# A change to a kernel

A Trainium2 kernel in raw Bass. Each change is traced through the code before it is run; then its result is given, and at the end why.

## The inputs

From the reference program:

~~~python
kernel_name = 'mk_decoder_postln_d1_seqx_r8_446aa3'
~~~

The reference program's inputs, by name, type and shape:

~~~text
x: float32 [8, 256, 128]
ctx_1024: float32 [8, 512, 128]
mask_BxS2_bk0: bool [8, 512]
L0_attn_q_proj_weight: float32 [128, 128]
L0_attn_k_proj_weight: float32 [128, 128]
L0_attn_v_proj_weight: float32 [128, 128]
L0_attn_o_proj_weight: float32 [128, 128]
L0_xattn_g1: float32 [128]
L0_xattn_b1: float32 [128]
L0_xattn_g2: float32 [128]
L0_xattn_b2: float32 [128]
L0_xattn_Wq: float32 [128, 1024]
L0_xattn_Wkv: float32 [128, 2048]
L0_xattn_Wout: float32 [1024, 128]
L0_ffn_w_router: float32 [128, 8]
L0_ffn_w1: float32 [8, 128, 256]
L0_ffn_w3: float32 [8, 128, 256]
L0_ffn_w2: float32 [8, 256, 128]
L0_ffn_sw1: float32 [128, 256]
L0_ffn_sw3: float32 [128, 256]
L0_ffn_sw2: float32 [256, 128]
~~~

## The kernel

This version passes the check below. Parts that the changes do not touch are left out, as marked.

~~~python
from contextlib import ExitStack
import concourse.bass as bass
from concourse import mybir
ALU = mybir.AluOpType
ACT = mybir.ActivationFunctionType
AX = mybir.AxisListType
F32 = mybir.dt.float32
F32R = mybir.dt.float32r
U8 = mybir.dt.uint8
U32 = mybir.dt.uint32
P = 128
BANK = 512
SLOTS = 3
O_BANK = 2 * SLOTS
# ... lines 15 to 19 left out
    def __init__(self, batch, steps, jobs, start, previous, parity=0):
        self.batch, self.steps, self.parity = batch, steps, parity
        mine = [s for s in steps if s[0] in jobs]
        both = [(k, r - 1, i) for k, r, i in previous if k in jobs] + mine
        self.slot, self.before = {}, {}
# ... lines 25 to 28 left out
        self.count = len(mine)
    def moved(self, batch):
        w = Window(batch, self.steps, (), 0, (), self.parity)
        w.slot, w.before = self.slot, self.before
        return w
def plan_windows(batches, steps_of, jobs, unroll):
# ... lines 35 to 37 left out
    for b in range(-1, batches + 1):
        w = Window(b, kept(b), jobs, start, previous, parity=b % 2)
        windows.append(w)
        start, previous = start + w.count, w.steps
    first, last = windows[1], windows[batches]
    looped = windows[2:2 + unroll]
    assert (batches - 2) % unroll == 0 and (unroll * looped[0].count) % SLOTS == 0
    for n, w in enumerate(windows[2:batches]):
        assert w.slot == looped[n % unroll].slot and w.before == looped[n % unroll].before
    return windows[0], first, looped, last, windows[batches + 1]
def run_windows(engine, plan, batches, emit):
    prologue, first, looped, last, tail = plan
    emit(prologue)
    emit(first)
    with engine.Fori(0, (batches - 2) // len(looped)) as turn:
        for n, w in enumerate(looped):
            emit(w.moved(turn * len(looped) + 1 + n))
    emit(last)
    emit(tail)
def hold(dve, place):
    dve.memset(place, 0.0)
# ... lines 59 to 64 stand in the diff
    C = ctx.shape[1]
    T = S // P
    CT = C // P
    KT = CT + T
    KEYS = C + S
    SH = 16
    SD = D // SH
    SG = 4
    XH = 16
    XD = xwq.shape[1] // XH
    PAIRS = XH // 2
    INNER = XH * XD
    E, _, HID = w1.shape
    HB = HID // P
    NE = E + 1
    assert D == P and XD == 64 and SD == 8 and S == 2 * P and HB == 2
    top = ExitStack()
    def sem(name):
        return top.enter_context(nc.semaphore(name))
    def sb(stack, name, shape, dt=F32):
        return stack.enter_context(nc.sbuf_tensor(name, shape, dt))
    with top:
        ps = top.enter_context(nc.psum_tensor("ps", [P, 8, BANK], F32))
        def slot(s, n=2 * BANK, at=0):
            return ps[:, 2 * s:2 * s + 2, :].rearrange("p a b -> p (a b)")[:, at:at + n]
        ident = sb(top, "ident", [P, P])
# ... lines 91 to 97 left out
        gb = sb(top, "gb", [P, 4])
# ... lines 99 to 114 left out
        m.sw1, m.sw3, m.sw2, m.B, m.S, m.D = sw1, sw3, sw2, B, S, D
        m.T, m.C, m.CT, m.KT, m.KEYS, m.SH = T, C, CT, KT, KEYS, SH
        m.SD, m.SG, m.XH, m.XD, m.PAIRS, m.INNER = SD, SG, XH, XD, PAIRS, INNER
        m.E, m.NE, m.HID, m.HB, m.ident, m.ones = E, NE, HID, HB, ident, ones
        m.state, m.stats, m.mean, m.rstd, m.gb, m.w_rt = state, stats, mean, rstd, gb, w_rt
        m.ctx_all, m.keep_all, m.wk_hi, m.wk_lo, m.wv_hi, m.wv_lo = ctx_all, keep_all, wk_hi, wk_lo, wv_hi, wv_lo
        m.wq_hi, m.wq_lo, m.wout = wq_hi, wq_lo, wout
        self_attention(nc, sem, sb, ps, slot, m)
        normalize(nc, sem, "n1", B * T, state, stats, mean, rstd, var, tmp, T, CT, KT, whole=True, again=True)
        cross_attention(nc, sem, sb, ps, slot, m)
        normalize(nc, sem, "n2", B * T, state, stats, mean, rstd, var, tmp, T, CT, KT)
        cross.close()
        experts(nc, sem, sb, ps, slot, m)
        normalize(nc, sem, "n3", B * T, state, stats, mean, rstd, var, tmp, T, CT, KT, out=out)
def normalize(nc, sem, name, tiles, state, stats, mean, rstd, var, tmp, T, CT, KT,
# ... lines 130 to 134 left out
    rows = stats[:, :, :].rearrange("p (b k) s -> p b k s", k=KT)
# ... lines 136 to 140 left out
    with nc.Block() as block:
        @block.vector
        def _(dve):
            count = [0]
            def link(instruction):
                count[0] += 1
                instruction.then_inc(chain, 1)
                dve.wait_ge(chain, count[0])
# ... lines 149 to 172 left out
            for n, everything in enumerate(rounds):
                moments(everything)
                reciprocal_root(n + 1, everything)
                if n == 0:
# ... lines 177 to 181 left out
                    dve.wait_ge(chain, count[0])
# ... lines 183 to 202 left out
def self_attention(nc, sem, sb, ps, slot, m):
    B, S, D, T, C, CT, KT = m.B, m.S, m.D, m.T, m.C, m.CT, m.KT
    SH, SD, SG, XH, INNER = m.SH, m.SD, m.SG, m.XH, m.INNER
    ident, state, stats, gb = m.ident, m.state, m.stats, m.gb
    ctx_all, keep_all, wout, w_rt = m.ctx_all, m.keep_all, m.wout, m.w_rt
    SCALE = float(SD) ** -0.5
    HG = SH // SG
    QROWS = P // HG
    PV_COLS = 3 * P
    RING = 8
    mem = ExitStack()
# ... lines 214 to 219 left out
        sb(mem, n, [P, SG, 4, 32], F32R) for n in ("aq_hi", "aq_lo", "ak_hi", "ak_lo"))
# ... lines 221 to 230 left out
    k_parts = sb(mem, "k_parts", [P, SG, S], F32R)
    q_parts = sb(mem, "q_parts", [P, 2, S], F32R)
    q_head = sb(mem, "q_head", [P, 4, S], F32R)
    vals = sb(mem, "vals", [P, 2, T, SH, 32])
# ... lines 235 to 242 left out
    probs_t = sb(mem, "probs_t", [P, RING, PV_COLS])
# ... lines 244 to 255 left out
    full = {k: sem(f"a_{k}_full") for k in ("T", "KQ", "V", "S", "PT", "R", "OUT")}
# ... lines 257 to 259 left out
    v_ready = sem("a_v_ready")
    masked_ready = sem("a_masked_ready")
    exp_done = sem("a_exp_done")
    pt_act, pt_dve = sem("a_pt_act"), sem("a_pt_dve")
    rsum_ready = sem("a_rsum_ready")
    wide_ready = sem("a_wide_ready")
    rsum_t_ready = sem("a_rsum_t_ready")
    pv_done = sem("a_pv_done")
    heads_ready = sem("a_heads_ready")
    added = sem("a_added")
    measured = sem("a_measured")
    jobs = {"T", "KQ", "V", "S", "PT", "R", "OUT"}
    def taken(kind, batch, i):
        if kind == "PT":
            return (pt_dve if i % 2 else pt_act), batch * (SH // 2) + i // 2 + 1
        semaphore, per, extra = {
            "T": (x_ready, T, 1), "KQ": (kq_ready, 2 * SG, 2), "V": (v_ready, 1, 1),
# ... lines 277 to 307 stand in the diff
        @block.sync
        def _(sp):
            for i, w in enumerate((m.wq, m.wk, m.wv, m.wo)):
                sp.dma_start(raw[:, i, :], w).then_inc(loaded_w, 16)
            def emit(w):
                for kind, rel, i in w.steps:
                    if kind == "T" and i == 0:
                        b = w.batch + rel
                        wait(sp, added, (b - 1) * T)
                        wait(sp, loaded_x, 16 * b)
                        sp.dma_start(x_in[:, (w.parity + rel) % 2, :, :], x_rows[b]).then_inc(loaded_x, 16)
            run_windows(sp, plan, B, emit)
            sp.wait_ge(loaded_rest, 16 * 7)
        @block.gpsimd
        def _(pool):
            pool.memset(ident[:, :], 0.0).then_inc(consts, 1)
# ... lines 324 to 326 left out
            pool.affine_select(out=ident[:, :], in_=ident[:, :], compare_op=ALU.not_equal, fill=1.0,
# ... lines 328 to 330 left out
            dst = ((m.wk_lo[:, :], raw_kv[:, 0:INNER], m.wk_hi[:, :]),
                   (m.wv_lo[:, :], raw_kv[:, INNER:2 * INNER], m.wv_hi[:, :]))
            for i, (lo, whole, hi) in enumerate(dst):
                pool.wait_ge(cross_hi, i + 1)
                pool.tensor_tensor(lo, whole, hi.bitcast(F32), ALU.subtract).then_inc(cross_lo, 1)
            pool.wait_ge(cross_hi, 4)
            for r in range(2):
                pool.tensor_tensor(m.wq_lo[:, :, r, :], raw_q[:, :].rearrange("p (h c) -> p h c", h=XH),
# ... lines 339 to 345 stand in the diff
                        pool.tensor_tensor(rsum_wide[:, i % 2, :, :, :].rearrange("p t h c -> p (t h) c"),
                                           m.ones[:, :].rearrange("p (a c) -> p a c", c=32),
                                           src.broadcast_to([P, T * HG, 32]), ALU.mult).then_inc(wide_ready, 1)
            run_windows(pool, plan, B, emit)
        @block.scalar
        def _(act):
            for w_in, o in ((m.xwkv, raw_kv[:, :]), (m.xwq, raw_q[:, :])):
                act.dma_start(o, w_in).then_inc(loaded_kv, 16)
            for n, w_in in enumerate((m.g1, m.b1, m.g2, m.b2)):
                act.dma_start(gb[:, n:n + 1], w_in.rearrange("(p o) -> p o", o=1)).then_inc(loaded_rest, 16)
            act.dma_start(ctx_all[:, :, :], m.ctx.rearrange("b (j p) d -> p (b j) d", p=P)).then_inc(loaded_b, 16)
            act.dma_start(keep_all[:, :, :], m.mask.rearrange("b c -> (b c)").partition_broadcast(P)
                          .rearrange("p (b c) -> p b c", b=B)).then_inc(loaded_rest, 16)
# ... lines 359 to 361 left out
            nc.scalar.activation(m.wk_hi[:, :], raw_kv[:, 0:INNER], ACT.Copy).then_inc(cross_hi, 1)
            nc.scalar.activation(m.wv_hi[:, :], raw_kv[:, INNER:2 * INNER], ACT.Copy).then_inc(cross_hi, 1)
            for r in range(2):
                nc.scalar.activation(m.wq_hi[:, :, r, :], raw_q[:, :].rearrange("p (h c) -> p h c", h=XH),
                                     ACT.Copy).then_inc(cross_hi, 1)
            def emit(w):
                for kind, rel, i in w.steps:
                    b, par = w.batch + rel, (w.parity + rel) % 2
                    s = w.slot.get((kind, rel, i))
                    if kind == "T":
                        act.wait_ge(full["T"], b * T + i + 1)
                        nc.scalar.activation(xt_hi[:, par, i * P:(i + 1) * P], slot(s, P), ACT.Copy).then_inc(xh_done, 1)
                    if kind == "KQ":
                        act.wait_ge(full["KQ"], b * SG + i + 1)
                        wait(act, kq_ready, 2 * (b * SG + i))
                        nc.scalar.activation(round_kq[:, :, :], ps[:, 2 * s:2 * s + 2, 0:S], ACT.Copy).then_inc(round_done, 1)
                    if kind == "V":
                        act.wait_ge(full["V"], b + 1)
                        wait(act, pv_done, (b - 1) * SG)
                        nc.scalar.activation(vals[:, par, :, :, :].rearrange("p t h c -> p (t h c)"), slot(s),
                                             ACT.Copy).then_inc(v_ready, 1)
                    if kind == "EXP":
                        n = b * SH + i
                        g = i // HG
                        wait(act, pt_dve if i % 2 else pt_act, b * (SH // 2) + (i - 4 - i % 2) // 2 + 1)
                        wait(act, rsum_ready, b * SG + g - 1)
                        for j, (lo, hi) in enumerate(((0, P), (P, PV_COLS))):
                            act.wait_ge(masked_ready, T * n + j + 1)
                            nc.scalar.activation(probs[:, i % 4, lo:hi], masked[:, i % 2, lo:hi], ACT.Exp,
                                                 scale=-1.0, bias=low[:, i % 2, j:j + 1],
                                                 accum_out=sums[:, g % 2, j, i % HG:i % HG + 1]).then_inc(exp_done, 1)
                    if kind == "PT" and i % 2 == 0:
                        act.wait_ge(full["PT"], b * SH + i + 1)
                        wait(act, pv_done, b * SG + i // HG - 1)
                        nc.scalar.activation(probs_t[:, i % RING, :], slot(s, PV_COLS), ACT.Copy).then_inc(pt_act, 1)
                    if kind == "R":
                        act.wait_ge(full["R"], b * SG + i + 1)
                        wait(act, heads_ready, b * SG + i - 1)
                        nc.scalar.activation(rsum_t[:, i % 2, :], slot(s, S), ACT.Copy).then_inc(rsum_t_ready, 1)
            run_windows(act, plan, B, emit)
        @block.vector
        def _(dve):
            count = [0]
            def link(instruction):
                count[0] += 1
                instruction.then_inc(setup, 1)
                dve.wait_ge(setup, count[0])
# ... lines 409 to 424 left out
            link(dve.tensor_tensor(wt_lo[:, :, :], wt[:, :, :], wt_hi[:, :, :].bitcast(F32), ALU.subtract))
            for hi, lo, n in ((aq_hi, aq_lo, 0), (ak_hi, ak_lo, 1)):
                for g in range(SG):
                    for dst, src in ((hi, wt_hi[:, n, :].bitcast(F32)), (lo, wt_lo[:, n, :])):
                        dve.tensor_copy(dst[:, g, :, :],
                                        src[:, 32 * g:32 * g + 32].unsqueeze(1).broadcast_to([P, 4, 32]))
            dve.tensor_copy(av_hi[:, :, 0:SD], wt_hi[:, 2, :].bitcast(F32).rearrange("p (h c) -> p h c", h=SH))
            dve.tensor_copy(av_lo[:, :, 0:SD], wt_lo[:, 2, :].rearrange("p (h c) -> p h c", h=SH))
            dve.wait_ge(wt_full, 2)
            dve.tensor_copy(wo_t[:, :, :].rearrange("p g d -> p (g d)"), slot(1, SG * D)).then_inc(weights, 1)
            dve.wait_ge(loaded_b, 16)
            def emit(w):
                for kind, rel, i in w.steps:
                    b, par = w.batch + rel, (w.parity + rel) % 2
                    s = w.slot.get((kind, rel, i))
                    if kind == "T":
# ... lines 441 to 447 stand in the diff
                                                 op0=ALU.mult, op1=ALU.add).then_inc(kq_ready, 1)
                        dve.scalar_tensor_tensor(out=q_parts[:, i % 2, :], in0=round_kq[:, 1, :].bitcast(F32),
                                                 scalar=part[:, 1:2], in1=ps[:, 2 * s + 1, 0:S],
                                                 op0=ALU.mult, op1=ALU.add).then_inc(kq_ready, 1)
                    if kind == "QH":
                        g = i // HG
                        dve.wait_ge(kq_ready, 2 * (b * SG + g) + 2)
                        wait(dve, full["S"], b * SH + i - 3)
                        dve.tensor_scalar(q_head[:, i % 4, :], q_parts[:, g % 2, :].bitcast(F32),
                                          head_of[:, i % HG:i % HG + 1], None, ALU.mult).then_inc(qh_ready, 1)
                    if kind == "S":
                        n = b * SH + i
                        dve.wait_ge(consts, 5)
                        dve.wait_ge(full["S"], n + 1)
                        wait(dve, exp_done, T * (n - 1))
                        hold(dve, spare[:, i % 2:i % 2 + 1])
                        for j, (lo, hi) in enumerate(((0, P), (P, PV_COLS))):
                            dve.tensor_tensor_reduce(masked[:, i % 2, lo:hi], slot(s, hi - lo, j * S),
                                                     causal[:, S - (hi - lo):S], 1.0, 3e38, ALU.add, ALU.min,
                                                     low[:, i % 2, j:j + 1]).then_inc(masked_ready, 1)
                    if kind == "PT" and i % 2 == 1:
# ... lines 469 to 475 stand in the diff
                        dve.reciprocal(rsum[:, i % 2, :, :], sums[:, i % 2, :, :]).then_inc(rsum_ready, 1)
                    if kind == "NORM":
                        n = b * SG + i
                        dve.wait_ge(rsum_t_ready, n + 1)
                        dve.wait_ge(pv_done, n + 1)
                        wait(dve, full["OUT"], b * T)
                        dve.tensor_tensor(heads_t[:, i, :], ps[:, O_BANK + i % 2, 0:S], rsum_t[:, i % 2, :],
                                          ALU.mult).then_inc(heads_ready, 1)
                    if kind == "OUT":
                        dve.wait_ge(full["OUT"], b * T + i + 1)
                        dve.tensor_tensor(state[:, bass.ds(b * T + i, 1), :], slot(s, D).unsqueeze(1),
                                          x_in[:, par, i:i + 1, :], ALU.add).then_inc(added, 1)
                        if i == 0:
                            for j in range(CT):
                                last = dve.bn_stats(stats[:, bass.ds(b * KT + j, 1), :], ctx_all[:, bass.ds(b * CT + j, 1), :])
                        else:
                            dve.wait_ge(added, b * T + T)
                            for j in range(T):
                                last = dve.bn_stats(stats[:, bass.ds(b * KT + CT + j, 1), :], state[:, bass.ds(b * T + j, 1), :])
# ... lines 495 to 497 left out
        def _(pe):
# ... lines 499 to 509 left out
            def emit(w):
                for kind, rel, i in w.steps:
                    b, par = w.batch + rel, (w.parity + rel) % 2
                    s = w.slot.get((kind, rel, i))
                    if s is not None and w.before[kind, rel, i]:
                        k0, r0, i0 = w.before[kind, rel, i]
                        wait(pe, *taken(k0, w.batch + r0, i0))
                    if kind == "T":
                        if i == 0:
                            pe.wait_ge(loaded_x, 16 * (b + 1))
                        nc.tensor.transpose(slot(s, P), x_in[:, par, i, :], ident[:, :]).then_inc(full["T"], 1)
                    if kind == "KQ":
# ... lines 522 to 528 left out
                        last.then_inc(full["KQ"], 1)
                    if kind == "V":
# ... lines 531 to 538 left out
                        last.then_inc(full["V"], 1)
                    if kind == "S":
                        pe.wait_ge(qh_ready, b * SH + i + 1)
# ... lines 542 to 545 left out
                    if kind == "PT":
                        pe.wait_ge(exp_done, T * (b * SH + i + 1))
                        for j in range(3):
                            last = nc.tensor.transpose(slot(s, P, j * P), probs[:, i % 4, j * P:(j + 1) * P], ident[:, :])
                        last.then_inc(full["PT"], 1)
                    if kind == "PV":
                        n = b * SG + i
                        pe.wait_ge(pt_act, (n + 1) * HG // 2)
                        pe.wait_ge(pt_dve, (n + 1) * HG // 2)
                        pe.wait_ge(v_ready, b + 1)
                        wait(pe, heads_ready, n - 1)
# ... lines 557 to 563 left out
                        last.then_inc(pv_done, 1)
                    if kind == "R":
                        pe.wait_ge(wide_ready, b * SG + i + 1)
                        for j in range(T):
                            last = nc.tensor.transpose(slot(s, P, j * P),
                                                       rsum_wide[:, i % 2, j, :, :].rearrange("p h c -> p (h c)"), ident[:, :])
                        last.then_inc(full["R"], 1)
                    if kind == "OUT":
                        pe.wait_ge(heads_ready, SG * (b + 1))
                        for g in range(SG):
                            last = nc.tensor.matmul(slot(s, D), heads_t[:, g, i * P:(i + 1) * P], wo_t[:, g, :],
                                                    start=(g == 0), stop=(g == SG - 1))
                        last.then_inc(full["OUT"], 1)
            run_windows(pe, plan, B, emit)
    mem.close()
def cross_attention(nc, sem, sb, ps, slot, m):
    B, S, D, T, C, CT, KT, KEYS = m.B, m.S, m.D, m.T, m.C, m.CT, m.KT, m.KEYS
    XH, XD, PAIRS, INNER = m.XH, m.XD, m.PAIRS, m.INNER
    ident, state, stats, mean, rstd, gb = m.ident, m.state, m.stats, m.mean, m.rstd, m.gb
    UNITS = XH * T
    Q_SCALE = -float(XD) ** -0.5
    mem = ExitStack()
# ... lines 586 to 594 stand in the diff
    masked = sb(mem, "xmasked", [P, 2, KEYS])
    spare = sb(mem, "xspare", [P, 2])
    low = sb(mem, "xlow", [P, 2])
    probs = sb(mem, "xprobs", [P, 4, KEYS])
    sums = sb(mem, "xsums", [P, 4, 2, T])
# ... lines 600 to 606 stand in the diff
    normed_ready = sem("x_normed_ready")
# ... lines 608 to 613 stand in the diff
    masked_ready = sem("x_masked_ready")
    exp_done = sem("x_exp_done")
    pt_act, pt_dve = sem("x_pt_act"), sem("x_pt_dve")
    rsum_ready = sem("x_rsum_ready")
    wide_ready = sem("x_wide_ready")
    rsum_t_ready = sem("x_rsum_t_ready")
    pv_done = sem("x_pv_done")
    heads_ready = sem("x_heads_ready")
    added = sem("x_added")
    measured = sem("x_measured")
    jobs = {"T", "K", "Q", "V", "S", "PT", "R", "OUT"}
    def taken(kind, batch, i):
# ... lines 626 to 661 stand in the diff
        def _(pool):
# ... lines 663 to 674 stand in the diff
                                                      rsum[:, i % 2, :, j:j + 1].broadcast_to([P, 2, XD]), ALU.mult)
                        last.then_inc(wide_ready, 1)
            run_windows(pool, plan, B, emit)
        @block.scalar
        def _(act):
            def emit(w):
                for kind, rel, i in w.steps:
# ... lines 682 to 704 stand in the diff
                            wait(act, pt_dve, b * (UNITS // 2) + (i - 5) // 2 + 1)
                        act.wait_ge(masked_ready, n + 1)
                        nc.scalar.activation(probs[:, i % 4, :], masked[:, i % 2, :], ACT.Exp, scale=-1.0,
                                             bias=low[:, i % 2:i % 2 + 1],
# ... lines 709 to 716 stand in the diff
                        wait(act, heads_ready, b * PAIRS + i - 1)
                        nc.scalar.activation(rsum_t[:, i % 2, :], slot(s, S), ACT.Copy).then_inc(rsum_t_ready, 1)
            run_windows(act, plan, B, emit)
        @block.vector
        def _(dve):
            dve.memset(bar[:, :, C:KEYS], 0.0).then_inc(bar_zeroed, 1)
            def emit(w):
                for kind, rel, i in w.steps:
                    b, par = w.batch + rel, (w.parity + rel) % 2
                    s = w.slot.get((kind, rel, i))
                    if kind == "NORMED":
                        for j in range(KT):
                            src = (m.ctx_all[:, bass.ds(b * CT + j, 1), :] if j < CT
                                   else state[:, bass.ds(b * T + j - CT, 1), :])
                            last = dve.tensor_scalar(normed[:, j:j + 1, :], src, mean[:, bass.ds(b * KT + j, 1)],
                                                     rstd[:, bass.ds(b * KT + j, 1)], ALU.subtract, ALU.mult)
                        last.then_inc(normed_ready, 1)
                    if kind == "BAR":
# ... lines 735 to 751 stand in the diff
                                                 in0=slot(s, 2 * S), scalar=Q_SCALE,
                                                 in1=q_hi[:, i % 2, :, :].rearrange("p h t -> p (h t)").bitcast(F32),
                                                 op0=ALU.mult, op1=ALU.subtract).then_inc(q_ready, 1)
                    if kind == "S":
                        n = b * UNITS + i
                        dve.wait_ge(bar_zeroed, 1)
                        if i == 0:
                            dve.wait_ge(bar_ready, b + 1)
                        dve.wait_ge(full["S"], n + 1)
                        wait(dve, exp_done, n - 1)
                        hold(dve, spare[:, i % 2:i % 2 + 1])
                        dve.tensor_tensor_reduce(masked[:, i % 2, :], slot(s, KEYS), bar[:, par, :], 1.0, 3e38,
# ... lines 764 to 773 stand in the diff
                        dve.reciprocal(rsum[:, i % 2, :, :], sums[:, i % 4, :, :]).then_inc(rsum_ready, 1)
# ... lines 775 to 781 stand in the diff
                    if kind == "OUT":
                        dve.wait_ge(full["OUT"], b + 1)
                        tokens = state[:, bass.ds(b * T, T), :]
                        dve.tensor_tensor(tokens, slot(s, T * D).rearrange("p (t d) -> p t d", t=T), tokens,
                                          ALU.add).then_inc(added, 1)
                        dve.wait_ge(added, b + 1)
                        for j in range(T):
                            last = dve.bn_stats(stats[:, bass.ds(b * KT + CT + j, 1), :], state[:, bass.ds(b * T + j, 1), :])
                        last.then_inc(measured, 1)
            run_windows(dve, plan, B, emit)
        @block.tensor
        def _(pe):
            wk_hi, wk_lo, wv_hi, wv_lo = m.wk_hi, m.wk_lo, m.wv_hi, m.wv_lo
            def emit(w):
                for kind, rel, i in w.steps:
                    b, par = w.batch + rel, (w.parity + rel) % 2
                    s = w.slot.get((kind, rel, i))
                    if s is not None and w.before[kind, rel, i]:
                        k0, r0, i0 = w.before[kind, rel, i]
# ... lines 801 to 808 stand in the diff
                        wh, wl = (a[:, i * P:(i + 1) * P] for a in (wk_hi, wk_lo))
                        for lo, hi in ((0, C), (C, KEYS)):
                            o = slot(s, hi - lo, lo)
                            nc.tensor.matmul(o, wh, y_hi[:, par, lo:hi], start=True, stop=False)
                            nc.tensor.matmul(o, wh, y_lo[:, par, lo:hi], start=False, stop=False)
                            last = nc.tensor.matmul(o, wl, y_hi[:, par, lo:hi], start=False, stop=True)
                        last.then_inc(full["K"], 1)
                    if kind == "Q":
                        pe.wait_ge(y_split, b + 1)
                        for h in range(2):
                            o = slot(s, S, h * S)
                            wh, wl = (a[:, 2 * i + h, :, :].rearrange("p r c -> p (r c)") for a in (m.wq_hi, m.wq_lo))
                            nc.tensor.matmul(o, wh, y_hi[:, par, C:KEYS], start=True, stop=False)
                            nc.tensor.matmul(o, wh, y_lo[:, par, C:KEYS], start=False, stop=False)
                            last = nc.tensor.matmul(o, wl, y_hi[:, par, C:KEYS], start=False, stop=True)
# ... lines 824 to 832 stand in the diff
                        last.then_inc(full["V"], 1)
                    if kind == "S":
                        pair, h, t = i // 4, i // 2 % 2, i % 2
                        if i % 4 == 0:
                            pe.wait_ge(k_ready, 2 * (b * PAIRS + pair + 1))
                            pe.wait_ge(q_ready, b * PAIRS + pair + 1)
                        for lo, hi in ((0, C), (C, KEYS)):
                            for q, first in ((q_hi, True), (q_lo, False)):
                                last = nc.tensor.matmul(slot(s, hi - lo, lo), q[:, pair % 2, h, t * P:(t + 1) * P],
                                                        k_parts[:, pair % 2, h, lo:hi], start=first, stop=not first)
                        last.then_inc(full["S"], 1)
                    if kind == "PT":
                        pe.wait_ge(exp_done, b * UNITS + i + 1)
                        for j in range(KT):
# ... lines 847 to 864 stand in the diff
                        for j in range(T):
                            last = nc.tensor.transpose(slot(s, P, j * P),
                                                       rsum_wide[:, i % 2, j, :, :].rearrange("p h c -> p (h c)"), ident[:, :])
                        last.then_inc(full["R"], 1)
                    if kind == "OUT":
                        pe.wait_ge(heads_ready, PAIRS * (b + 1))
                        for t in range(T):
                            for pair in range(PAIRS):
                                last = nc.tensor.matmul(slot(s, D, t * D), heads_t[:, pair, t * P:(t + 1) * P],
                                                        m.wout[:, pair, :], start=(pair == 0), stop=(pair == PAIRS - 1))
                        last.then_inc(full["OUT"], 1)
            run_windows(pe, plan, B, emit)
    mem.close()
def experts(nc, sem, sb, ps, slot, m):
    B, S, D, T, CT, KT, E, NE, HID, HB = m.B, m.S, m.D, m.T, m.CT, m.KT, m.E, m.NE, m.HID, m.HB
    ident, state, stats, w_rt = m.ident, m.state, m.stats, m.w_rt
    TILES = B * T
    mem = ExitStack()
# ... lines 883 to 910 left out
    full = {k: sem(f"e_{k}_full") for k in ("H", "Y")}
# ... lines 912 to 921 left out
    steps = []
# ... lines 923 to 926 left out
    with nc.Block() as block:
# ... lines 928 to 936 left out
        def _(pool):
# ... lines 938 to 941 left out
            pool.tensor_tensor(up_lo[:, 1, :, :], w_up[:, 1, :, :], up_hi[:, 1, :, :].bitcast(F32),
                               ALU.subtract).then_inc(up_ready, 1)
        @block.scalar
        def _(act):
            for n in range(2):
                act.wait_ge(loaded[n], 32)
                nc.scalar.activation(up_hi[:, n, :, :], w_up[:, n, :, :], ACT.Copy).then_inc(up_hi_done, 1)
            for n in range(TILES // 8):
                act.wait_ge(xt_full, n + 1)
                nc.scalar.activation(xt[:, n * 8 * P:(n + 1) * 8 * P], slot(n), ACT.Copy).then_inc(xt_copied, 1)
            act.wait_ge(gap_ready, 1)
            nc.scalar.activation(gap[:, :], gap[:, :], ACT.Exp).then_inc(exp_gap, 1)
            def emit(w):
                for kind, rel, i in w.steps:
                    if kind == "H":
                        n, s = (w.batch + rel) * NE + i, w.slot[kind, rel, i]
                        act.wait_ge(full["H"], n + 1)
                        wait(act, hidden_ready, n - 2)
# ... lines 960 to 963 left out
        def _(dve):
            count = [0]
            def link(instruction):
                count[0] += 1
                instruction.then_inc(chain, 1)
                dve.wait_ge(chain, count[0])
            for n in range(TILES // 8):
                cols = slice(n * 8 * P, (n + 1) * 8 * P)
                dve.wait_ge(xt_copied, n + 1)
                dve.tensor_copy(xt_hi[:, cols], xt[:, cols]).then_inc(xh_done, 1)
                dve.wait_ge(xh_done, n + 1)
                dve.tensor_tensor(xt_lo[:, cols], xt[:, cols], xt_hi[:, cols].bitcast(F32), ALU.subtract).then_inc(x_ready, 1)
            dve.wait_ge(up_hi_done, 1)
            dve.tensor_tensor(up_lo[:, 0, :, :], w_up[:, 0, :, :], up_hi[:, 0, :, :].bitcast(F32),
                              ALU.subtract).then_inc(up_ready, 1)
# ... lines 979 to 993 left out
            dve.tensor_tensor(gap[:, :], best[:, 1, :], best[:, 0, :], ALU.subtract).then_inc(gap_ready, 1)
# ... lines 995 to 1003 left out
            def emit(w):
                for kind, rel, i in w.steps:
                    b, s = w.batch + rel, w.slot[kind, rel, i]
                    n = b * NE + i
                    if kind == "H":
                        dve.wait_ge(silu_done, n + 1)
                        wait(dve, full["Y"], n - 2)
                        dve.tensor_tensor(hidden[:, i % 3, :], slot(s, HB * S, BANK),
                                          silu[:, i % 3, :], ALU.mult).then_inc(hidden_ready, 1)
                    if kind == "Y":
                        dve.wait_ge(full["Y"], n + 1)
                        for j in range(T):
                            tokens = state[:, bass.ds(b * T + j, 1), :]
                            y = slot(s, D, j * D).unsqueeze(1)
                            wait(dve, summed, n * T + j - 1)
# ... lines 1019 to 1031 left out
        def _(pe):
# ... lines 1033 to 1045 left out
            def emit(w):
                for kind, rel, i in w.steps:
                    b, s = w.batch + rel, w.slot[kind, rel, i]
                    n = b * NE + i
                    if w.before[kind, rel, i]:
                        k0, r0, i0 = w.before[kind, rel, i]
                        wait(pe, *taken(k0, w.batch + r0, i0))
# ... lines 1053 to 1062 left out
                    if kind == "Y":
# ... lines 1064 to 1069 left out
                        last.then_inc(full["Y"], 1)
# ... lines 1071 to 1076 left out
def kernel(**inputs):
# ... lines 1078 to 1082 left out
    for name in INPUTS:
# ... lines 1084 to 1087 left out
        args.append(nc.dram_tensor(f"in_{name}", a.shape, mybir.dt.from_np(a.dtype), kind="ExternalInput").ap())
# ... lines 1089 to 1091 left out
~~~

## The check

Each version is built for the chip and then run in the instruction-level simulator with its race detector on. The run must end, and the outputs must be finite and agree with the reference within bounds. A version can fail by a data race, a semaphore race, a deadlock, NaN or inf, wrong values, a read of memory that it has not written, or a refusal by the build. The simulator fills memory that was never written with NaN and refuses most reads of bytes that still belong to an earlier tile. The race detector takes semaphore waits and drains, with what follows from them, as order. Queue order serves between TensorE's matmuls and transposes, except in the row-tile case below; on another engine it does not order a compute instruction's write after an earlier compute instruction's read, whatever the distance. It also counts as data races, when nothing orders them, two engines on one PSUM bank and 32-partition quadrant, reads included; two matmuls from different row tiles of one tiling mode into one bank and quadrant; and two Pool instructions in which different Q7 cores both read or both write the same 16 partitions, the cores being counted from each operand's start partition. A wait on an engine's compute instruction covers its earlier compute instructions. Most reads of SBUF or PSUM bytes last written under another tensor's name are refused, padding included.

## Change 1, to the kernel above

~~~diff
--- before.py
+++ after.py
@@ -59,6 +59,8 @@
 def wait(engine, semaphore, count):
     if not isinstance(count, int) or count > 0:
         engine.wait_ge(semaphore, count)
+def least(count, limit):
+    return min(count, limit) if isinstance(count, int) else count
 def decoder_layer(nc, x, ctx, mask, wq, wk, wv, wo, g1, b1, g2, b2, xwq, xwkv, xwout,
                   w_router, w1, w3, w2, sw1, sw3, sw2, out):
     B, S, D = x.shape
@@ -277,31 +279,30 @@
             "S": (masked_ready, SH * T, T), "R": (rsum_t_ready, SG, 1), "OUT": (added, T, 1)}[kind]
         return semaphore, batch * per + i * extra + extra
     steps = []
+    def late(kind, t, lag, per=1):
+        i = (t - lag) // per
+        n = SH // per
+        steps.append((kind, i // n, i % n))
     for t in range(SH):
         steps.append(("S", 0, t))
-        late = t - 2
-        steps.append(("PT", late // SH, late % SH))
-        steps.append(("EXP", 0, t))
+        if t % HG == 0:
+            late("KQ", t, -HG, HG)
+            late("PV", t, 8, HG)
         if t % HG == 1:
-            nxt = t // HG + 1
-            steps.append(("KQ", nxt // SG, nxt % SG))
-        if t % HG == 2:
-            g = (t - 6) // HG
-            steps.append(("R", g // SG, g % SG))
+            late("PARTS", t, -HG + 1, HG)
+            late("RSUM", t, 5, HG)
+            late("NORM", t, 9, HG)
         if t % HG == 3:
-            g = (t - 7) // HG
-            steps.append(("PV", g // SG, g % SG))
-        if t % HG == 0:
-            g = (t - 8) // HG
-            steps.append(("NORM", g // SG, g % SG))
-        nxt = t + 2
-        steps.append(("QH", nxt // SH, nxt % SH))
-        if t == 5:
+            late("R", t, 7, HG)
+        if t == 6:
             steps += [("OUT", -1, 0), ("OUT", -1, 1)]
-        if t == 8:
+        if t == 9:
             steps += [("T", 1, 0), ("T", 1, 1)]
         if t == 10:
             steps.append(("V", 1, 0))
+        late("PT", t, 3)
+        steps.append(("EXP", 0, t))
+        late("QH", t, -3)
     plan = plan_windows(B, steps, jobs, 2)
     x_rows = m.x.rearrange("b (j p) d -> b p j d", p=P)
     with nc.Block() as block:
@@ -339,7 +340,7 @@
                                    m.wq_hi[:, :, r, :].bitcast(F32), ALU.subtract).then_inc(cross_lo, 1)
             def emit(w):
                 for kind, rel, i in w.steps:
-                    if kind == "R":
+                    if kind == "RSUM":
                         n = (w.batch + rel) * SG + i
                         pool.wait_ge(rsum_ready, n + 1)
                         src = rsum[:, i % 2, :, :].rearrange("p t h -> p (t h)").unsqueeze(2)
@@ -441,7 +442,8 @@
                         dve.wait_ge(xh_done, b * T + i + 1)
                         dve.tensor_tensor(xt_lo[:, par, i * P:(i + 1) * P], slot(s, P),
                                           xt_hi[:, par, i * P:(i + 1) * P].bitcast(F32), ALU.subtract).then_inc(x_ready, 1)
-                    if kind == "KQ":
+                    if kind == "PARTS":
+                        s = w.slot["KQ", rel, i]
                         dve.wait_ge(round_done, b * SG + i + 1)
                         dve.scalar_tensor_tensor(out=k_parts[:, i, :], in0=round_kq[:, 0, :].bitcast(F32),
                                                  scalar=part[:, 0:1], in1=ps[:, 2 * s, 0:S],
@@ -469,7 +471,7 @@
                         dve.wait_ge(full["PT"], b * SH + i + 1)
                         wait(dve, pv_done, b * SG + i // HG - 1)
                         dve.tensor_copy(probs_t[:, i % RING, :], slot(s, PV_COLS)).then_inc(pt_dve, 1)
-                    if kind == "R":
+                    if kind == "RSUM":
                         n = b * SG + i
                         dve.wait_ge(exp_done, T * HG * (n + 1))
                         wait(dve, wide_ready, n - 1)
@@ -586,9 +588,10 @@
     bar = sb(mem, "bar", [P, 2, KEYS])
     normed = sb(mem, "normed", [P, KT, D])
     y = sb(mem, "y", [P, KEYS])
+    k_raw = sb(mem, "k_raw", [P, KEYS])
     y_hi = sb(mem, "y_hi", [P, 2, KEYS], F32R)
     y_lo = sb(mem, "y_lo", [P, 2, KEYS], F32R)
-    vals = sb(mem, "xvals", [P, 2, KT, INNER])
+    vals = sb(mem, "xvals", [P, 2, KT, 4 * XD])
     k_parts = sb(mem, "xk_parts", [P, 2, 2, KEYS], F32R)
     q_hi = sb(mem, "q_hi", [P, 2, 2, S], F32R)
     q_lo = sb(mem, "q_lo", [P, 2, 2, S], F32R)
@@ -600,7 +603,7 @@
     rsum = sb(mem, "xrsum", [P, 2, 2, T])
     rsum_wide = sb(mem, "xrsum_wide", [P, 2, T, 2, XD])
     rsum_t = sb(mem, "xrsum_t", [P, 2, S])
-    probs_t = sb(mem, "xprobs_t", [P, 2, KT, T, P])
+    probs_t = sb(mem, "xprobs_t", [P, 4, KT, T, P])
     heads_t = sb(mem, "xheads_t", [P, PAIRS, S])
     bar_zeroed = sem("x_bar_zeroed")
     bar_ready = sem("x_bar_ready")
@@ -608,6 +611,7 @@
     full = {k: sem(f"x_{k}_full") for k in ("T", "K", "Q", "V", "S", "PT", "R", "OUT")}
     y_ready = sem("x_y_ready")
     yh_done, y_split = sem("x_yh_done"), sem("x_y_split")
+    k_out = sem("x_k_out")
     kh_done, k_ready = sem("x_kh_done"), sem("x_k_ready")
     qh_done, q_ready = sem("x_qh_done"), sem("x_q_ready")
     v_ready = sem("x_v_ready")
@@ -626,36 +630,36 @@
         if kind == "PT":
             return (pt_dve if i % 2 else pt_act), batch * (UNITS // 2) + i // 2 + 1
         semaphore, per, extra = {
-            "T": (y_ready, 2, 2), "K": (k_ready, 2 * PAIRS, 2), "Q": (q_ready, PAIRS, 1), "V": (v_ready, KT, 1),
+            "T": (y_ready, 2, 1), "K": (k_out, PAIRS, 1), "Q": (q_ready, PAIRS, 1), "V": (v_ready, PAIRS, 1),
             "S": (masked_ready, UNITS, 1), "R": (rsum_t_ready, PAIRS, 1), "OUT": (added, 1, 1)}[kind]
         return semaphore, batch * per + i * extra + extra
     steps = []
+    def late(kind, t, lag, per=1):
+        i = (t - lag) // per
+        n = UNITS // per
+        steps.append((kind, i // n, i % n))
     for t in range(UNITS):
         steps.append(("S", 0, t))
-        steps.append(("PT", (t - 3) // UNITS, (t - 3) % UNITS))
+        if t % 4 == 0:
+            late("K", t, -4, 4)
+        if t % 4 == 1:
+            late("Q", t, -3, 4)
+            late("SPLIT", t, -3, 4)
+            late("RSUM", t, 5, 4)
+        if t % 4 == 2:
+            late("V", t, -2, 4)
+            late("NORM", t, 10, 4)
+        if t % 4 == 3:
+            late("R", t, 7, 4)
+            late("PV", t, 7, 4)
+        if t == 8:
+            steps += [("OUT", -1, 0), ("NORMED", 1, 0), ("BAR", 1, 0)]
+        if t == 12:
+            steps += [("T", 1, 0), ("T", 1, 1)]
+        if t == 14:
+            steps.append(("Y", 1, 0))
+        late("PT", t, 3)
         steps.append(("EXP", 0, t))
-        if t % 2 == 0:
-            head = (t - 6) // 2
-            steps.append(("PV", head // XH, head % XH))
-        if t % 4 == 1:
-            pair = (t - 9) // 4
-            steps.append(("NORM", pair // PAIRS, pair % PAIRS))
-            pair = t // 4 + 1
-            steps.append(("K", pair // PAIRS, pair % PAIRS))
-        if t % 4 == 2:
-            pair = (t - 6) // 4
-            steps.append(("R", pair // PAIRS, pair % PAIRS))
-        if t % 4 == 3:
-            pair = t // 4 + 1
-            steps.append(("Q", pair // PAIRS, pair % PAIRS))
-        if t == 7:
-            steps.append(("OUT", -1, 0))
-        if t == 8:
-            steps += [("NORMED", 1, 0), ("BAR", 1, 0)]
-        if t == 11:
-            steps.append(("T", 1, 0))
-        if t >= 15 and t % 2 == 1 and (t - 15) // 2 < KT:
-            steps.append(("V", 1, (t - 15) // 2))
     plan = plan_windows(B, steps, jobs, 2)
     with nc.Block() as block:
         @block.gpsimd
@@ -663,12 +667,23 @@
             def emit(w):
                 for kind, rel, i in w.steps:
                     b, par = w.batch + rel, (w.parity + rel) % 2
-                    if kind == "T":
+                    if kind == "SPLIT":
+                        n = b * PAIRS + i
+                        wait(pool, wide_ready, n - 2)
+                        if i == 5:
+                            wait(pool, y_split, least(b + 2, B))
+                        for h, src, dst in ((0, slice(0, XD), slice(XD, P)), (1, slice(XD, P), slice(0, XD))):
+                            pool.wait_ge(kh_done, 2 * n + h + 1)
+                            wait(pool, k_ready, 2 * n + h)
+                            pool.tensor_tensor(k_parts[dst, i % 2, h, :], k_raw[src, :],
+                                               k_parts[src, i % 2, h, :].bitcast(F32), ALU.subtract).then_inc(k_ready, 1)
+                    if kind == "Y":
                         pool.wait_ge(yh_done, b + 1)
                         pool.tensor_tensor(y_lo[:, par, :], y[:, :], y_hi[:, par, :].bitcast(F32),
                                            ALU.subtract).then_inc(y_split, 1)
-                    if kind == "R":
+                    if kind == "RSUM":
                         pool.wait_ge(rsum_ready, b * PAIRS + i + 1)
+                        wait(pool, k_ready, least(2 * (b * PAIRS + i + 3), 2 * B * PAIRS))
                         for j in range(T):
                             last = pool.tensor_tensor(rsum_wide[:, i % 2, j, :, :],
                                                       m.ones[:, 0:P].rearrange("p (a c) -> p a c", c=XD),
@@ -682,23 +697,25 @@
                     b, par = w.batch + rel, (w.parity + rel) % 2
                     s = w.slot.get((kind, rel, i))
                     if kind == "T":
-                        act.wait_ge(full["T"], b + 1)
+                        act.wait_ge(full["T"], 2 * b + i + 1)
                         wait(act, y_split, b)
-                        for lo, hi, g in ((0, C, 0), (C, KEYS, 2)):
-                            nc.scalar.activation(y[:, lo:hi], slot(s, hi - lo, lo), ACT.Identity,
-                                                 scale=gb[:, g:g + 1], bias=gb[:, g + 1:g + 2]).then_inc(y_ready, 1)
+                        lo, hi, g = ((0, C, 0), (C, KEYS, 2))[i]
+                        nc.scalar.activation(y[:, lo:hi], slot(s, hi - lo), ACT.Identity,
+                                             scale=gb[:, g:g + 1], bias=gb[:, g + 1:g + 2]).then_inc(y_ready, 1)
                     if kind == "K":
                         act.wait_ge(full["K"], b * PAIRS + i + 1)
-                        for h, rows in ((0, slice(0, XD)), (1, slice(XD, P))):
-                            nc.scalar.activation(k_parts[rows, i % 2, h, :], slot(s, KEYS)[rows], ACT.Copy).then_inc(kh_done, 1)
+                        wait(act, k_ready, 2 * (b * PAIRS + i))
+                        nc.scalar.activation(k_raw[:, :], slot(s, KEYS), ACT.Copy).then_inc(k_out, 1)
                     if kind == "Q":
                         act.wait_ge(full["Q"], b * PAIRS + i + 1)
                         nc.scalar.activation(q_hi[:, i % 2, :, :].rearrange("p h t -> p (h t)"), slot(s, 2 * S),
                                              ACT.Copy, scale=Q_SCALE).then_inc(qh_done, 1)
                     if kind == "V":
-                        act.wait_ge(full["V"], b * KT + i + 1)
-                        wait(act, pv_done, (b - 1) * XH)
-                        nc.scalar.activation(vals[:, par, i, :], slot(s), ACT.Copy).then_inc(v_ready, 1)
+                        act.wait_ge(full["V"], b * PAIRS + i + 1)
+                        wait(act, pv_done, b * PAIRS + i // 2 * 2 - 2)
+                        half = slice(i % 2 * (KT // 2), (i % 2 + 1) * (KT // 2))
+                        nc.scalar.activation(vals[:, i // 2 % 2, half, :].rearrange("p k c -> p (k c)"),
+                                             slot(s, KT // 2 * 4 * XD), ACT.Copy).then_inc(v_ready, 1)
                     if kind == "EXP":
                         pair, n = i // 4, b * UNITS + i
                         if i % 2:
@@ -709,8 +726,8 @@
                                              accum_out=sums[:, pair % 4, i // 2 % 2, i % 2:i % 2 + 1]).then_inc(exp_done, 1)
                     if kind == "PT" and i % 2 == 0:
                         act.wait_ge(full["PT"], b * UNITS + i + 1)
-                        wait(act, pv_done, b * XH + i // 2 - 1)
-                        nc.scalar.activation(probs_t[:, i // 2 % 2, :, 0, :],
+                        wait(act, pv_done, b * PAIRS + i // 4 - 1)
+                        nc.scalar.activation(probs_t[:, i // 2 % 4, :, 0, :],
                                              slot(s, KEYS).rearrange("p (k t) -> p k t", k=KT), ACT.Copy).then_inc(pt_act, 1)
                     if kind == "R":
                         act.wait_ge(full["R"], b * PAIRS + i + 1)
@@ -735,17 +752,13 @@
                         wait(dve, masked_ready, (b - 1) * UNITS)
                         dve.tensor_scalar(bar[:, par:par + 1, 0:C], m.keep_all[:, bass.ds(b, 1), :].bitcast(U8), -BIG, BIG,
                                           ALU.mult, ALU.add).then_inc(bar_ready, 1)
-                    if kind == "T":
+                    if kind == "Y":
                         dve.wait_ge(y_ready, 2 * (b + 1))
                         dve.tensor_copy(y_hi[:, par, :], y[:, :]).then_inc(yh_done, 1)
-                    if kind == "K":
-                        n = b * PAIRS + i
-                        for h, src, dst in ((0, slice(0, XD), slice(XD, P)), (1, slice(XD, P), slice(0, XD))):
-                            dve.wait_ge(kh_done, 2 * n + h + 1)
-                            if h == 0:
-                                dve.wait_ge(kh_done, 2 * n + 2)
-                            dve.tensor_tensor(k_parts[dst, i % 2, h, :], slot(s, KEYS)[src],
-                                              k_parts[src, i % 2, h, :].bitcast(F32), ALU.subtract).then_inc(k_ready, 1)
+                    if kind == "SPLIT":
+                        dve.wait_ge(k_out, b * PAIRS + i + 1)
+                        for h, rows in ((0, slice(0, XD)), (1, slice(XD, P))):
+                            dve.tensor_copy(k_parts[rows, i % 2, h, :], k_raw[rows, :]).then_inc(kh_done, 1)
                     if kind == "Q":
                         dve.wait_ge(qh_done, b * PAIRS + i + 1)
                         dve.scalar_tensor_tensor(out=q_lo[:, i % 2, :, :].rearrange("p h t -> p (h t)"),
@@ -764,10 +777,10 @@
                                                  ALU.add, ALU.min, low[:, i % 2:i % 2 + 1]).then_inc(masked_ready, 1)
                     if kind == "PT" and i % 2 == 1:
                         dve.wait_ge(full["PT"], b * UNITS + i + 1)
-                        wait(dve, pv_done, b * XH + i // 2 - 1)
-                        dve.tensor_copy(probs_t[:, i // 2 % 2, :, 1, :],
+                        wait(dve, pv_done, b * PAIRS + i // 4 - 1)
+                        dve.tensor_copy(probs_t[:, i // 2 % 4, :, 1, :],
                                         slot(s, KEYS).rearrange("p (k t) -> p k t", k=KT)).then_inc(pt_dve, 1)
-                    if kind == "R":
+                    if kind == "RSUM":
                         n = b * PAIRS + i
                         dve.wait_ge(exp_done, 4 * (n + 1))
                         wait(dve, wide_ready, n - 1)
@@ -775,7 +788,7 @@
                     if kind == "NORM":
                         n = b * PAIRS + i
                         dve.wait_ge(rsum_t_ready, n + 1)
-                        dve.wait_ge(pv_done, 2 * (n + 1))
+                        dve.wait_ge(pv_done, n + 1)
                         wait(dve, full["OUT"], b)
                         dve.tensor_tensor(heads_t[:, i, :], ps[:, O_BANK + i % 2, 0:S], rsum_t[:, i % 2, :],
                                           ALU.mult).then_inc(heads_ready, 1)
@@ -801,8 +814,8 @@
                         wait(pe, *taken(k0, w.batch + r0, i0))
                     if kind == "T":
                         pe.wait_ge(normed_ready, b + 1)
-                        for j in range(KT):
-                            last = nc.tensor.transpose(slot(s, P, j * P), normed[:, j, :], ident[:, :])
+                        for n, j in enumerate((range(CT), range(CT, KT))[i]):
+                            last = nc.tensor.transpose(slot(s, P, n * P), normed[:, j, :], ident[:, :])
                         last.then_inc(full["T"], 1)
                     if kind == "K":
                         pe.wait_ge(y_split, b + 1)
@@ -824,9 +837,11 @@
                         last.then_inc(full["Q"], 1)
                     if kind == "V":
                         pe.wait_ge(y_split, b + 1)
-                        yh, yl = (a[:, par, i * P:(i + 1) * P] for a in (y_hi, y_lo))
-                        for c in range(INNER // BANK):
-                            o, cols = slot(s, BANK, c * BANK), slice(c * BANK, (c + 1) * BANK)
+                        cols = slice(i // 2 * 4 * XD, (i // 2 + 1) * 4 * XD)
+                        for n in range(KT // 2):
+                            j = i % 2 * (KT // 2) + n
+                            yh, yl = (a[:, par, j * P:(j + 1) * P] for a in (y_hi, y_lo))
+                            o = slot(s, 4 * XD, n * 4 * XD)
                             nc.tensor.matmul(o, yh, wv_hi[:, cols], start=True, stop=False)
                             nc.tensor.matmul(o, yh, wv_lo[:, cols], start=False, stop=False)
                             last = nc.tensor.matmul(o, yl, wv_hi[:, cols], start=False, stop=True)
@@ -847,18 +862,18 @@
                             last = nc.tensor.transpose(slot(s, P, j * P), probs[:, i % 4, j * P:(j + 1) * P], ident[:, :])
                         last.then_inc(full["PT"], 1)
                     if kind == "PV":
-                        n = b * XH + i
-                        pe.wait_ge(pt_act, n + 1)
-                        pe.wait_ge(pt_dve, n + 1)
-                        if i == 0:
-                            pe.wait_ge(v_ready, KT * (b + 1))
-                        if i % 2 == 0:
-                            wait(pe, heads_ready, b * PAIRS + i // 2 - 1)
-                        rows = slice((i % 2) * XD, (i % 2) * XD + XD)
+                        n = b * PAIRS + i
+                        pe.wait_ge(pt_act, 2 * (n + 1))
+                        pe.wait_ge(pt_dve, 2 * (n + 1))
+                        pe.wait_ge(v_ready, b * PAIRS + i // 2 * 2 + 2)
+                        wait(pe, heads_ready, n - 1)
                         for j in range(KT):
-                            last = nc.tensor.matmul(ps[rows, O_BANK + i // 2 % 2, 0:S], vals[:, par, j, i * XD:(i + 1) * XD],
-                                                    probs_t[:, i % 2, j, :, :].rearrange("p t q -> p (t q)"),
-                                                    start=(j == 0), stop=(j == KT - 1), skip_group_check=True)
+                            for h in range(2):
+                                c = (i % 2 * 2 + h) * XD
+                                last = nc.tensor.matmul(ps[h * XD:(h + 1) * XD, O_BANK + i % 2, 0:S],
+                                                        vals[:, i // 2 % 2, j, c:c + XD],
+                                                        probs_t[:, (2 * i + h) % 4, j, :, :].rearrange("p t q -> p (t q)"),
+                                                        start=(j == 0), stop=(j == KT - 1), skip_group_check=True)
                         last.then_inc(pv_done, 1)
                     if kind == "R":
                         pe.wait_ge(wide_ready, b * PAIRS + i + 1)
~~~

### Trace

1. Hunks, in order.
- `least(count, limit)` caps integer counts only.
- Self-attention steps: new `late`; KQ split into KQ and PARTS, R into RSUM and R; lags changed; OUT at 6, T at 9.
- Self engines: Pool and DVE use RSUM; DVE PARTS reads slot `w.slot["KQ", rel, i]`.
- Cross buffers: `k_raw` added, `vals` cut to 4*XD columns, `probs_t` raised to four heads; semaphore `k_out` added.
- Cross `taken`: T 2/1, K on `k_out`, V on PAIRS.
- Cross steps: SPLIT, Y, RSUM added; T in two; V eight per batch; PV per pair.
- Pool gains the K low-part subtraction and extra waits; ACT copies K to `k_raw`; DVE makes the high parts; PE changes T, V, PV.

2. Shape of C. The old cross jobs number 32+32+8+8+8+KT+1+1 = 90+KT, and `(unroll * looped[0].count) % SLOTS == 0` held, so KT is a multiple of 3. The S split at C and the 1024-column slot point to C=512, KT=6, KEYS=768. `KT // 2` is then 3 and loses no key tile. New counts: cross 32+32+8+8+8+8+2+1 = 99, self 16+16+4+4+2+1+2 = 45; 198 and 90 are multiples of 3. The periodic slot asserts hold. Part of `Window` is left out.

3. Self schedule. KQ i is at t=4i-4, PARTS at 4i-3, QH i at t=i-3, RSUM at 4i+5, R at 4i+7, PV at 4i+8, NORM at 4i+9. PARTS shares KQ's rel: t=12 and t=13 both give (1,0), so the slot key exists. QH 4 at t=1 follows PARTS 1 at t=1. Does PARTS g overwrite `q_parts` while QH of g-2 still reads, both on DVE? S 4g-3 waits `full["S"]`, and PE had waited for `qh_ready` 4g-2, which covers QH 4g-5. Ordered.

4. Self buffers. `round_kq`: ACT KQ i waits `kq_ready` 2(b*SG+i), which is PARTS i-1 at 4i-7. Ring of 8: PT of group g waits for PV g-2 at t=4g, before t=4g+3. RSUM i precedes NORM i-1 in t=4i+5; can Pool rewrite `rsum_wide[i%2]` before PE reads R i-2? NORM i-2 at 4i+1 waited `rsum_t_ready`, DVE then raises `rsum_ready`, and Pool waits on it. Closed.

5. Self batch edge. NORM 3 of b-1 falls at t=5, OUT at t=6, NORM 0 of b at t=9 with `wait(dve, full["OUT"], b * T)`. V for b+1 at t=10 waits for all PV of b-1, the last at t=4. The x load waits `added` b*T from t=6. The prologue keeps its old order T, T, V, KQ, so the left-out setup waits meet the same sequence.

6. Cross K path. K i at 4i-4: ACT waits `k_ready` 2n before writing `k_raw`; that is Pool SPLIT i-1, which itself waited `kh_done`, so both readers are finished. DVE SPLIT at 4i-3 waits `k_out` and writes `k_parts[i%2]`. The last reader of pair i-2 is S 4i-5; DVE has just waited `full["S"]` for S 4i-3. Pool's writes to the other halves follow `kh_done`, inheriting that. PE S waits `k_ready` 2(n+1). The slot is released at `k_out`, and DVE no longer reads it.

7. Operands of Pool SPLIT. h=0 reads `k_raw[0:64]` and `k_parts[0:64]` and writes partitions 64:128; h=1 mirrors it. All are in SBUF, both inputs start together, and no PSUM is touched, which GpSimd may not access. The Trainium skill says ordinary Pool work uses a core's own 16 partitions; the check counts cores from each operand's start, so a shifted output is foreseen there. Bytes are written before the reads: ACT for `k_raw`, DVE for the high halves.

8. Pool core conflict. SPLIT uses cores 0-3 on partitions 64-127; RSUM and Y use cores 4-7 there. The Trainium skill's GPSIMD page says consecutive Pool instructions are no barrier between cores, so each neighbouring pair of SPLIT with RSUM or Y needs a wait.
- RSUM then SPLIT n: the last RSUM is n-3, at t=4n-7; `wait(pool, wide_ready, n - 2)` covers it exactly.
- SPLIT then RSUM i: at t=4i+5 SPLIT i+2 was just issued; the wait 2(n+3) covers it.
- h=0 then h=1: `wait(pool, k_ready, 2 * n + h)` covers it.
- SPLIT 4 (t=13) then Y (t=14): RSUM 2 at t=13 waited for 10 = 2*5, so SPLIT 4 is complete.
- Y then SPLIT 5 (t=17): `y_split` b+2 covers it.
- Prologue Y 0 then SPLIT 0 (t=29): `kh_done` follows `k_out`, `full["K"]` and `y_split` 1.

9. Ends of those counts. RSUM 6 of the last batch asks 16B+2, capped to 16B; RSUM 7 in the tail is capped too. Looped RSUM 6 asks 2(8b+9), supplied by SPLIT (b+1,0) at t=29. SPLIT 5 in the last window asks min(B+1,B)=B. Looped b reaches B-2, asking at most B. No wait is unreachable.

10. Cross V and PV. V i at 4i-2 fills slab i//2%2, key half i%2. PV i at 4i+7 asks `v_ready` 8b+2(i//2)+2; for i=0 that is V 0 and 1, at t=30 of the previous window and t=2. For i=2m, V waits `pv_done` 2m-2, meaning PV 2m-3 at t=8m-5, before t=8m-2, and that is the last reader of slab m-2. Columns: pair 3, h=1 is head 7, slab 1, c=192, so column 448 = 7*64. V outputs sit at 0, 256, 512, none crossing a bank, each group finished before the next start.

11. PV interleaves h=0 and h=1 in one bank. The outputs are partitions 0-63 and 64-127, so each start clears only its own two quadrants, as the PSUM page gives for trn2. Both use all 128 rows, so these are column tiles, not different row tiles. NORM reads bank i%2 while PV i+1 writes the other; PV n waits `heads_ready` n-1.

12. `probs_t` slot head%4: PT of pair p waits `pv_done` p-1, PV p-2 at 4p-1, before PT 4p at 4p+3. PV waits 2(n+1) on each PT semaphore, met at 4i+6. EXP i odd waits PT i-4 on DVE; EXP even follows ACT's own wait on that PT's `full`.

13. T and Y. At t=12 the slots run S12, K4, T0, T1, PT9; every release is earlier in the list. `y` is rewritten after `y_split` b. `y_hi` of b+1 at t=14 overwrites b-1's, whose last reader V 7 precedes window b's S matmuls awaited by DVE. OUT at t=8 follows NORM 7 at t=6; NORM 0 at t=10 waits `full["OUT"]` b.

14. `sums[pair%4]`: EXP 4p waits `masked_ready`, raised by DVE after RSUM p-4. R i waits for NORM i-2 at 4i+2. Space falls: -36864 +12288 +3072 bytes.

15. Every wait points to an earlier step and every reused buffer has an ordering chain. The riskiest access is Pool SPLIT's shifted write beside RSUM and Y, closed by the `wide_ready`, `k_ready` and `y_split` waits. What remains is left-out code and acceptance of the shifted Pool operand. The forecast is a pass.

Verdict before the run: it passes the check (chance of passing: 85 in 100).

### Result

The version passed the check.

## Why change 1 passed

A near version failed with a data race:

~~~text
RaceCondition: Serialization hazard (Pool instruction with Q7 core 0 reading SBUF partitions 64-79 then Pool instruction with Q7 core 4 reading SBUF partitions 64-79): the earlier instruction is Pool instruction #53 and engine Pool is only synchronized with Pool instructions through #52 when the current instruction issues; two Q7 cores both reading, or both writing, the same 16 SBUF partitions at the same time can corrupt data and hang the Pool engine (seen on trn2 hardware). Make the Pool engine wait for the earlier instruction's completion before it issues the current one.
Earlier instruction:
[cut]
~~~

From that version to this one:

~~~diff
--- before.py
+++ after.py
@@ -60,4 +60,6 @@
     if not isinstance(count, int) or count > 0:
         engine.wait_ge(semaphore, count)
+def least(count, limit):
+    return min(count, limit) if isinstance(count, int) else count
 def decoder_layer(nc, x, ctx, mask, wq, wk, wv, wo, g1, b1, g2, b2, xwq, xwkv, xwout,
                   w_router, w1, w3, w2, sw1, sw3, sw2, out):
@@ -668,4 +670,7 @@
                     if kind == "SPLIT":
                         n = b * PAIRS + i
+                        wait(pool, wide_ready, n - 2)
+                        if i == 5:
+                            wait(pool, y_split, least(b + 2, B))
                         for h, src, dst in ((0, slice(0, XD), slice(XD, P)), (1, slice(XD, P), slice(0, XD))):
                             pool.wait_ge(kh_done, 2 * n + h + 1)
@@ -679,4 +684,5 @@
                     if kind == "RSUM":
                         pool.wait_ge(rsum_ready, b * PAIRS + i + 1)
+                        wait(pool, k_ready, least(2 * (b * PAIRS + i + 3), 2 * B * PAIRS))
                         for j in range(T):
                             last = pool.tensor_tensor(rsum_wide[:, i % 2, j, :, :],
~~~

The weak place is Pool. `SPLIT` works on 64-partition halves: with h=1 its inputs start at partition 64, so core 0 reads 64-79. `RSUM` and `Y` start at partition 0, so core 4 reads 64-79. The message names exactly that pair of cores, and Pool was synchronized only through #52 when the later instruction issued. The earlier instruction is therefore likely `SPLIT` with h=1 and the later likely `RSUM`; the cut text does not name them.

The message states the deciding rule, and the GPSIMD page agrees that consecutive Pool instructions are no barrier between cores.

`RSUM` i runs at t=4i+5, just after `SPLIT` i+2. `wait(pool, k_ready, least(2 * (b * PAIRS + i + 3), 2 * B * PAIRS))` asks for exactly that `SPLIT`'s second increment. `Y` at t=14 is covered by `RSUM` 2 at t=13, which waited for `SPLIT` 4.

The reverse turns are held by `wait(pool, wide_ready, n - 2)`, which covers `RSUM` n-3, and by `wait(pool, y_split, least(b + 2, B))` at `SPLIT` 5. `least` caps the integer counts, since in the last batch `RSUM` 6 would ask 16B+2 of 16B. Removing each wait alone was not run.

The trace in hindsight. The forecast was right. Step 8 decided it: it lists each turn between `SPLIT`, `RSUM` and `Y` and gives the wait that closes it, and step 9 shows that no capped count is out of reach. Step 2 inferred C=512 and KT=6 from divisibility, the S split and the 1024-column slot, and it left part of `Window` open. Step 7 left the shifted Pool operand to acceptance; the pass shows that the build and the simulator take it, and a run on a chip is not run.

To carry over. When a change adds Pool instructions whose operands start at another partition than their neighbours', check every adjacent Pool pair, in both directions and across batch edges, for a wait on the earlier one's completion. Check too that each such wait's count is still reached in the last batch.
